# A change to a kernel

A Trainium2 kernel in Tile for eight cores. Each change is traced through the code before it is run; then its result is given, and at the end why.

## The inputs

From the reference program:

~~~python
kernel_name = 'mk_conv_preact_d2_conv_nchw128_485cb5'
~~~

The reference program's inputs, by name, type and shape, before any split over the cores:

~~~text
x: bfloat16 [16, 128, 128, 128]
L0_conv_w_in: bfloat16 [256, 128]
L0_conv_b_in: bfloat16 [256]
L0_conv_kg_w1: bfloat16 [256, 256]
L0_conv_kg_b1: bfloat16 [256]
L0_conv_kg_w2: bfloat16 [2304, 256]
L0_conv_kg_b2: bfloat16 [2304]
L0_conv_w_out: bfloat16 [128, 256]
L0_conv_b_out: bfloat16 [128]
L1_conv_freq_mask: bfloat16 [1, 128, 1, 1]
L1_conv_amp_w: bfloat16 [128, 128]
L1_conv_amp_b: bfloat16 [128]
L1_conv_phase_w: bfloat16 [128, 128]
L1_conv_phase_b: bfloat16 [128]
~~~

## The kernel

This version passes the check below.

~~~python
import numpy as np
from concourse import mybir, bass
from concourse.libnrt import PhysicalAddress, get_dma_mask_from_physical
from concourse.replica_groups import logical_to_physical_core_id
BF = mybir.dt.bfloat16
F32 = mybir.dt.float32
AF = mybir.ActivationFunctionType
ALU = mybir.AluOpType
AX = mybir.AxisListType
ET = mybir.EngineType
NI, C, HID, NT = 16, 128, 256, 9
RPC, W = 16, 128
PX = RPC * W
NB, NU = 2, 12
GN_EPS = 1e-5
ALL8 = [list(range(8))]
BATCHES = [(0, 2), (2, 5), (5, 10), (10, 16)]
RING = 10
def input_shard_spec():
    return {}
def _constants():
    k = np.arange(128)
    ang = 2 * np.pi * (((k[:, None] + 64) * k[None, :]) % 128) / 128
    p1 = np.cos(ang).astype(np.float32)
    q1 = np.sin(ang).astype(np.float32)
    grp = (k[:, None] // 4 == k[None, :] // 4).astype(np.float32) / (32.0 * RPC * W)
    eye = np.eye(128, dtype=np.float32)
    base = np.stack([p1, q1, grp, eye], 1)
    border = np.zeros((8, 128, 4 * 8 + 252), np.float32)
    mask = np.zeros((8, 128, 2), np.float32)
    for r in range(8):
        mask[r, :, 0] = float(r > 0)
        mask[r, :, 1] = float(r < 7)
        for dy in range(3):
            for dx in range(3):
                t = dy * 3 + dx
                def val(h, w):
                    hh, ww = 16 * r + h + dy - 1, w + dx - 1
                    return 0.0 if (0 <= hh < 128 and 0 <= ww < 128) else -1.0
                for h in range(16):
                    for j, w in enumerate((0, 127)):
                        border[r, t, (h // 8) * 16 + (h % 2) * 8 + (h % 8 // 2) * 2 + j] = val(h, w) * (1 - 2 * (h % 2))
                for w in range(1, 127):
                    border[r, t, 32 + w - 1] = val(0, w)
                    border[r, t, 158 + w - 1] = -val(15, w)
    return base, border, mask
def kernel(tc, ins, outs):
    nc = tc.nc
    ins = {k: v[tuple(slice(None) for _ in v.shape)] for k, v in ins.items()}
    x, out = ins["x"], outs[0]
    base_np, border_np, mask_np = _constants()
    base_d = nc.inline_tensor(base_np, name="cbase")
    border_d = nc.inline_tensor(border_np, name="cborder")
    mask_d = nc.inline_tensor(mask_np, name="cmask")
    pid = nc.partition_id()
    from contextlib import ExitStack
    with ExitStack() as es:
        P = lambda name, bufs, **kw: es.enter_context(tc.tile_pool(name=name, bufs=bufs, **kw))
        cp = P("const", 1)
        wk = P("work", 2)
        sm = P("small", 2)
        pc = P("pc", 5, space=bass.MemoryType.PSUM)
        po = P("po", 2, space=bass.MemoryType.PSUM)
        ps = P("ps", 1, space=bass.MemoryType.PSUM)
        dp = P("dram", 1, space=bass.MemoryType.DRAM)
        def small(shape, dt, name, tag=None, bufs=None):
            kw = {} if bufs is None else {"bufs": bufs}
            return sm.tile(shape, dt, name=name, tag=tag or name, **kw)
        def psmall(name):
            return ps.tile([128, 512], F32, name=name, tag="ps")
        E_TOP, E_BOT = ((pid + 7) % 8) * RPC + RPC - 1, ((pid + 1) % 8) * RPC
        xt = {}
        def load_x(i, eng, halo=True):
            xt[i] = cp.tile([128, 18, W], BF, name=f"x{i}", tag="xr", bufs=RING)
            eng.dma_start(out=xt[i][:, 1:17, :], in_=x[i, :, bass.ds(pid * RPC, RPC), :])
            if halo:
                load_halo(i, eng)
        def load_halo(i, eng):
            eng.dma_start(out=xt[i][:, 0, :], in_=x[i, :, bass.ds(E_TOP, 1), :].rearrange("c h w -> c (h w)"))
            eng.dma_start(out=xt[i][:, 17, :], in_=x[i, :, bass.ds(E_BOT, 1), :].rearrange("c h w -> c (h w)"))
        def where(i):
            for bi, (a, b) in enumerate(BATCHES):
                if a <= i < b:
                    return bi, i - a
        lst = [small([128, b - a, 3], F32, f"lst{a}", tag=f"lst{a}", bufs=1) for a, b in BATCHES]
        def xflat(i):
            return xt[i][:, 1:17, :].rearrange("p h w -> p (h w)")
        def stat_sum(i):
            bi, j = where(i)
            junk = wk.tile([128, PX], BF, name=f"jk{i}", tag="e")[:] if i < 2 else xflat(i)
            nc.vector.tensor_scalar(out=junk, in0=xflat(i), scalar1=1.0, scalar2=0.0, op0=ALU.mult, op1=ALU.add, accum_out=lst[bi][:, j, 0:1])
        def stat_sq(i, k, dve=False):
            bi, j = where(i)
            v = xflat(i)[:, k * 1024:(k + 1) * 1024]
            acc_ = lst[bi][:, j, 1 + k:2 + k]
            if dve:
                junk = wk.tile([128, PX], BF, name=f"jk{i}_{k}", tag="e")
                nc.vector.scalar_tensor_tensor(out=junk[:, 0:1024], in0=v, scalar=1.0, in1=v, op0=ALU.mult, op1=ALU.mult, accum_out=acc_)
            else:
                junk = wk.tile([128, 1024], BF, name=f"ja{i}_{k}", tag="jq", bufs=1)
                nc.scalar.activation(out=junk[:], in_=v, func=AF.Square, accum_out=acc_)
        batch_ev = {}
        def batch_exchange(bi):
            a, b = BATCHES[bi]
            n = b - a
            every = small([128, 8, n, 3], F32, f"ev_b{bi}", tag="ev", bufs=1)
            with tc.collective(replica_groups=ALL8, shared_outs=[every[:]], sems=1) as cc:
                cc.remote_dma_broadcast_einops(every[:].rearrange("p r n k -> p r (n k)"), lst[bi][:].rearrange("p n k -> p (n k)"), remote_sem=cc.sems[0], repeat="R p f -> S p R f")
                cc.wait_inc(cc.sems[0], 16, acquire=[every[:]])
            batch_ev[bi] = every
        I32 = mybir.dt.int32
        clock = [0]
        due = {}
        chains = []
        def defer(k, f):
            due.setdefault(clock[0] + k, []).append(f)
        def run_slot(fs):
            clock[0] += 1
            for f in due.pop(clock[0], []):
                f()
            for f in fs:
                f()
        def tick():
            while chains:
                if next(chains[0], "end") != "end":
                    return
                chains.pop(0)
        def finish_chains():
            while chains:
                tick()
        def drain():
            while due:
                run_slot(())
            finish_chains()
        def rsqrt_of_var(y, g0, g1, name, n):
            v = small([128, n, 1], F32, f"v_{name}", tag=f"v{n}")
            t = small([128, n, 1], F32, f"rt_{name}", tag=f"rt{n}")
            nc.vector.tensor_tensor(out=v[:], in0=g0, in1=g0, op=ALU.mult)
            yield
            nc.vector.tensor_tensor(out=v[:], in0=g1, in1=v[:], op=ALU.subtract)
            yield
            nc.vector.tensor_scalar(out=v[:], in0=v[:], scalar1=0.0, scalar2=GN_EPS, op0=ALU.max, op1=ALU.add)
            yield
            nc.vector.tensor_scalar(out=t[:].bitcast(I32), in0=v[:].bitcast(I32), scalar1=1, scalar2=None, op0=ALU.logical_shift_right)
            yield
            nc.vector.tensor_scalar(out=y[:].bitcast(I32), in0=t[:].bitcast(I32), scalar1=-1.0, scalar2=float(0x5F3759DF), op0=ALU.mult, op1=ALU.add)
            yield
            for _ in range(3):
                nc.vector.tensor_tensor(out=t[:], in0=y[:], in1=y[:], op=ALU.mult)
                yield
                nc.vector.scalar_tensor_tensor(out=t[:], in0=t[:], scalar=-0.5, in1=v[:], op0=ALU.mult, op1=ALU.mult)
                yield
                nc.vector.scalar_tensor_tensor(out=y[:], in0=t[:], scalar=1.5, in1=y[:], op0=ALU.add, op1=ALU.mult)
                yield
        man = es.enter_context(tc.manual_schedule(engines={ET.PE, ET.Activation, ET.DVE, ET.Pool, ET.SP}))
        load_x(0, nc.sync, halo=False)
        load_x(1, nc.sync, halo=False)
        base = cp.tile([128, 4, 128], F32, name="base")
        nc.scalar.dma_start(out=base[:], in_=base_d[:, :, :])
        win = wk.tile([128, 2, C], BF, name="win", tag="yb0")
        nc.scalar.dma_start(out=win[:], in_=ins["L0_conv_w_in"].rearrange("(h o) c -> o h c", h=2))
        w1 = wk.tile([128, 2, HID], BF, name="w1", tag="yb0")
        nc.scalar.dma_start(out=w1[:], in_=ins["L0_conv_kg_w1"].rearrange("(h o) c -> o h c", h=2))
        w2 = []
        for h in range(2):
            w2.append(wk.tile([128, NT, HID], BF, name=f"w2_{h}", tag="wt"))
            nc.gpsimd.dma_start(out=w2[h][:], in_=ins["L0_conv_kg_w2"].rearrange("(h o t) j -> o h t j", h=2, t=NT)[:, h])
        vec = cp.tile([128, 8], BF, name="vec")
        for j, (nm, n) in enumerate([("L0_conv_b_in", 2), ("L0_conv_kg_b1", 2)]):
            nc.scalar.dma_start(out=vec[:, 2 * j:2 * j + 2], in_=ins[nm].rearrange("(h p) -> p h", h=2))
        binr = cp.tile([16, HID], BF, name="binr")
        nc.gpsimd.dma_start(out=binr[:], in_=ins["L0_conv_b_in"].rearrange("(a n) -> a n", a=1).broadcast_to((16, HID)))
        def load_b2(name, eng):
            t = small([16, 2304], BF, f"b2r_{name}", tag="bk", bufs=1)
            eng.dma_start(out=t[:], in_=ins["L0_conv_kg_b2"].rearrange("(a n) -> a n", a=1).broadcast_to((16, 2304)))
            return t
        b2r0 = load_b2("b0", nc.gpsimd)
        load_halo(0, nc.sync)
        border_f = wk.tile([128, 284], F32, name="border_f", tag="x1", bufs=3)
        nc.sync.dma_start(out=border_f[:], in_=border_d[bass.ds(pid, 1), :, :].rearrange("a p f -> p (a f)"))
        mask = cp.tile([128, 2], F32, name="mask")
        nc.sync.dma_start(out=mask[:], in_=mask_d[bass.ds(pid, 1), :, :].rearrange("a p f -> p (a f)"))
        for j, nm in enumerate(["L0_conv_b_out", "L1_conv_amp_b", "L1_conv_phase_b"]):
            nc.sync.dma_start(out=vec[:, 4 + j:5 + j], in_=ins[nm].rearrange("(p a) -> p a", a=1))
        nc.sync.dma_start(out=vec[:, 7:8], in_=ins["L1_conv_freq_mask"].rearrange("a c b d -> c (a b d)"))
        wout = wk.tile([128, 2, HID], BF, name="wout", tag="x1", bufs=3)
        nc.sync.dma_start(out=wout[:, 0, :], in_=ins["L0_conv_w_out"])
        nc.sync.dma_start(out=wout[:, 1, 0:128], in_=ins["L1_conv_amp_w"])
        nc.sync.dma_start(out=wout[:, 1, 128:256], in_=ins["L1_conv_phase_w"])
        ones = cp.tile([128, 128], BF, name="ones")
        nc.vector.memset(ones[:], 1.0)
        warm = small([128, 1], F32, "warm", bufs=1)
        nc.scalar.activation(out=warm[:], in_=ones[:, 0:1], func=AF.Mish)
        bkT = [cp.tile([128, HID], BF, name=f"bkT{j}") for j in range(3)]
        for j in range(3):
            nc.vector.memset(bkT[j][:], 0.0)
        identb = cp.tile([128, 128], BF, name="identb")
        nc.vector.tensor_copy(out=identb[:], in_=base[:, 3, :])
        def transpose_blocks(dst, blocks, name, eng):
            pt = pc.tile([128, 4, 128], BF, name=name, tag="pc")
            n = len(blocks)
            for j in range(n):
                nc.tensor.transpose(pt[:, j, :], blocks[j], identb[:])
            if eng is nc.scalar:
                nc.scalar.copy(out=dst, in_=pt[:, 0:n, :])
            else:
                nc.vector.tensor_copy(out=dst, in_=pt[:, 0:n, :])
        winT = cp.tile([128, 2, 128], BF, name="winT")
        w1T = cp.tile([128, 4, 128], BF, name="w1T")
        w2T = cp.tile([128, 36, 128], BF, name="w2T")
        woutT = cp.tile([128, 2, 128], BF, name="woutT")
        stat_sum(0)
        stat_sq(0, 0)
        transpose_blocks(winT[:], [win[:, h, :] for h in range(2)], "twin", nc.vector)
        transpose_blocks(w1T[:], [w1[:, oh, jh * 128:(jh + 1) * 128] for jh in range(2) for oh in range(2)], "tw1", nc.vector)
        stat_sq(0, 1)
        stat_sum(1)
        stat_sq(1, 0)
        stat_sq(1, 1, dve=True)
        batch_exchange(0)
        for i in range(2, 5):
            load_x(i, nc.gpsimd)
        load_halo(1, nc.gpsimd)
        w2b = [w2[h][:, t, jh * 128:(jh + 1) * 128] for h in range(2) for jh in range(2) for t in range(NT)]
        for g in range(9):
            transpose_blocks(w2T[:, 4 * g:4 * g + 4, :], w2b[4 * g:4 * g + 4], f"tw2{g}", nc.scalar)
        w2v = w2T[:].rearrange("p (h jh t) o -> p jh t h o", jh=2, t=NT)
        vf = cp.tile([128, 8], F32, name="vf")
        nc.vector.tensor_copy(out=vf[:], in_=vec[:])
        border = cp.tile([128, 284], BF, name="border")
        nc.vector.tensor_copy(out=border[:], in_=border_f[:])
        s_all = cp.tile([128, NI], F32, name="s_all")
        kd = {bi: dp.tile([b - a, NU, HID], BF, name=f"kd{a}") for bi, (a, b) in enumerate(BATCHES) if bi}
        bkd = {bi: dp.tile([b - a, NT, HID], BF, name=f"bkd{a}") for bi, (a, b) in enumerate(BATCHES) if bi}
        bps = {}
        def hidden(bi):
            a, b = BATCHES[bi]
            n = b - a
            nm = f"b{bi}"
            every = batch_ev[bi]
            pg = psmall(f"pg_{nm}")
            nc.tensor.matmul(pg[:, 0:24 * n], lhsT=base[:, 2, :], rhs=every[:].rearrange("p r n k -> p (r n k)"), start=True, stop=True)
            red = small([128, n, 1], F32, f"red_{nm}", tag=f"red{n}")
            nc.vector.tensor_reduce(out=red[:, :, 0], in_=every[:, :, :, 0].rearrange("p r n -> p n r"), axis=AX.X, op=ALU.add)
            g = small([128, n, 3], F32, f"g_{nm}", tag=f"g{n}")
            nc.vector.tensor_reduce(out=g[:], in_=pg[:, 0:24 * n].rearrange("p (r n k) -> p n k r", r=8, k=3), axis=AX.X, op=ALU.add)
            nc.vector.tensor_tensor(out=g[:, :, 1:2], in0=g[:, :, 1:2], in1=g[:, :, 2:3], op=ALU.add)
            s = small([128, n, 1], F32, f"s_{nm}", tag=f"s{n}")
            if bi == 0:
                for _ in rsqrt_of_var(s, g[:, :, 0:1], g[:, :, 1:2], nm, n):
                    pass
            else:
                chains.append(rsqrt_of_var(s, g[:, :, 0:1], g[:, :, 1:2], nm, n))
                for _ in range(3):
                    yield
                finish_chains()
            zf = small([128, n, 1], F32, f"zf_{nm}", tag=f"zf{n}")
            nc.vector.scalar_tensor_tensor(out=zf[:], in0=red[:], scalar=1.0 / (8 * PX), in1=g[:, :, 0:1], op0=ALU.mult, op1=ALU.subtract)
            z = small([128, n, 1], BF, f"z_{nm}", tag=f"z{n}")
            nc.vector.tensor_tensor(out=z[:], in0=zf[:], in1=s[:], op=ALU.mult)
            yield
            pp = psmall(f"pp_{nm}")
            for h in range(2):
                nc.tensor.matmul(pp[:, h * n:(h + 1) * n], lhsT=winT[:, h, :], rhs=z[:, :, 0], start=True, stop=True)
            pooled = small([128, 2, n], BF, f"pl_{nm}", tag=f"pl{n}")
            for h in range(2):
                nc.vector.tensor_scalar(out=pooled[:, h, :], in0=pp[:, h * n:(h + 1) * n], scalar1=vf[:, h:h + 1], scalar2=None, op0=ALU.add)
            zm = small([128, n, 1], BF, f"zm_{nm}", tag=f"zm{n}")
            nc.vector.scalar_tensor_tensor(out=zm[:], in0=g[:, :, 0:1], scalar=-1.0, in1=s[:], op0=ALU.mult, op1=ALU.mult)
            nc.vector.tensor_copy(out=s_all[:, a:b], in_=s[:, :, 0])
            yield
            ph = psmall(f"ph_{nm}")
            for oh in range(2):
                for jh in range(2):
                    nc.tensor.matmul(ph[:, oh * n:(oh + 1) * n], lhsT=w1T[:, jh * 2 + oh, :], rhs=pooled[:, jh, :], start=(jh == 0), stop=(jh == 1))
            yield ph, zm
        def shifted_bias(bi, zm):
            n = BATCHES[bi][1] - BATCHES[bi][0]
            pb = psmall(f"pb_b{bi}")
            nc.tensor.matmul(pb[0:n, 0:HID], lhsT=zm[:, :, 0], rhs=winT[:].rearrange("p h o -> p (h o)"), start=True, stop=True)
            bp = small([16, HID], BF, f"bp_b{bi}", tag="bp", bufs=1)
            nc.vector.tensor_tensor(out=bp[0:n, :], in0=pb[0:n, 0:HID], in1=binr[0:n, :], op=ALU.add)
            bps[bi] = bp
        def batch(bi):
            a, b = BATCHES[bi]
            n = b - a
            nm = f"b{bi}"
            for r in hidden(bi):
                if r is None:
                    yield
            ph, zm = r
            hcx = small([128, 2, n], BF, f"hcx_{nm}", tag=f"hcx{n}")
            for h in range(2):
                nc.vector.tensor_scalar(out=hcx[:, h, :], in0=ph[:, h * n:(h + 1) * n], scalar1=vf[:, 2 + h:3 + h], scalar2=0.0, op0=ALU.add, op1=ALU.max)
            b2r = load_b2(nm, nc.gpsimd)
            yield
            shifted_bias(bi, zm)
            yield
            ksb = small([16, NU, HID], BF, f"ksb_{nm}", tag="ksb", bufs=1)
            b2v = b2r[:].rearrange("p (o t) -> p t o", t=NT)
            for t0 in range(0, NT, 2):
                nt = min(2, NT - t0)
                pk = psmall(f"pk_{nm}_{t0}")
                for jh in range(2):
                    nc.tensor.matmul(pk[0:n, 0:nt * HID], lhsT=hcx[:, jh, :], rhs=w2v[:, jh, t0:t0 + nt], start=(jh == 0), stop=(jh == 1))
                o = t0 if t0 < 6 else t0 + 3
                nc.vector.tensor_tensor(out=ksb[0:n, o:o + nt, :], in0=pk[0:n, 0:nt * HID].rearrange("p (t o) -> p t o", t=nt), in1=b2v[0:n, t0:t0 + nt, :], op=ALU.add)
                yield
            bk = small([16, NT, HID], BF, f"bk_{nm}", tag="bk", bufs=1)
            for q, o in enumerate((0, 3, 9)):
                nc.vector.tensor_tensor(out=bk[0:n, 3 * q:3 * q + 3], in0=ksb[0:n, o:o + 3], in1=bps[bi][0:n, :].rearrange("p (a o) -> p a o", a=1).broadcast_to((n, 3, HID)), op=ALU.mult)
                yield
            nc.sync.dma_start(out=bkd[bi][:], in_=bk[0:n, :, :])
            winograd(ksb[0:n], nm)
            nc.sync.dma_start(out=kd[bi][:], in_=ksb[0:n])
            yield
        def winograd(k, nm):
            n = k.shape[0]
            e02 = small([128, 3, HID], BF, f"e02_{nm}", tag="e02", bufs=1)
            nc.vector.tensor_tensor(out=e02[0:n], in0=k[:, 0:3], in1=k[:, 9:12], op=ALU.add)
            nc.vector.tensor_tensor(out=k[:, 6:9], in0=e02[0:n], in1=k[:, 3:6], op=ALU.subtract)
            nc.vector.tensor_tensor(out=k[:, 3:6], in0=e02[0:n], in1=k[:, 3:6], op=ALU.add)
            nc.vector.tensor_scalar(out=k[:, 3:9], in0=k[:, 3:9], scalar1=0.5, scalar2=None, op0=ALU.mult)
        kbs = {}
        b2d = b2r0[0:1, :].rearrange("p (o t) -> p t o", t=NT)
        def kernel_bias(pts, k, t0, nt):
            nc.tensor.matmul(pts[k][:, 0:nt * HID], lhsT=ones[0:1, :], rhs=b2d[:, t0:t0 + nt, :], start=True, stop=False)
        def direct(i, hb, pts=None, tap_engines="vvvvv"):
            kb = kbs[i] = wk.tile([128, NU, HID], BF, name=f"kb{i}", tag="kb", bufs=1)
            for k, t0 in enumerate(range(0, NT, 2)):
                nt = min(2, NT - t0)
                if pts is None:
                    pt = psmall(f"pk{i}_{t0}")
                    kernel_bias([pt], 0, t0, nt)
                else:
                    pt = pts[k]
                for jh in range(2):
                    nc.tensor.matmul(pt[:, 0:nt * HID], lhsT=hb[:, jh, :], rhs=w2v[:, jh, t0:t0 + nt], start=False, stop=(jh == 1))
                o = t0 if t0 < 6 else t0 + 3
                src = pt[:, 0:nt * HID].rearrange("p (t o) -> p t o", t=nt)
                if tap_engines[k] == "v":
                    nc.vector.tensor_copy(out=kb[:, o:o + nt], in_=src)
                else:
                    nc.scalar.copy(out=kb[:, o:o + nt], in_=src)
                yield
            bk = small([16, NT, HID], BF, f"bk{i}", tag="ksb", bufs=1)
            bpv = bps[0][0:2, :].rearrange("p (a o) -> p a o", a=1).broadcast_to((2, 3, HID))
            for o in (0, 3, 9):
                nc.vector.tensor_tensor(out=bk[0:2, min(o, 6):min(o, 6) + 3, :], in0=kb[0:2, o:o + 3], in1=bpv, op=ALU.mult)
                if i:
                    yield
            nc.sync.dma_start(out=bkT[i][0:NT, :], in_=bk[i:i + 1, :, :])
            winograd(kb[:], f"d{i}")
            yield
            if i == 0:
                weight_tensor(0)
            yield
        wts, biases = {}, {}
        def load_kernels(i):
            bi, j = where(i)
            kbs[i] = wk.tile([128, NU, HID], BF, name=f"kb{i}", tag="kb", bufs=1)
            nc.gpsimd.dma_start(out=kbs[i][:], in_=kd[bi][j:j + 1].broadcast_to((128, NU, HID)))
            nc.gpsimd.dma_start(out=bkT[i % 3][0:NT, :], in_=bkd[bi][j])
        def weight_tensor(i):
            kb = kbs[i]
            ws = wk.tile([128, HID], BF, name=f"ws{i}", tag="ws")
            nc.vector.tensor_scalar(out=ws[:], in0=winT[:].rearrange("p h o -> p (h o)"), scalar1=s_all[:, i:i + 1], scalar2=None, op0=ALU.mult)
            wt = wts[i] = wk.tile([128, NU, HID], BF, name=f"wt{i}", tag="wt")
            eng = nc.vector if i in (0, 1, 2, 3, 5, 6, 10) else nc.gpsimd
            for sl in ((slice(0, 128), slice(128, 256)) if i == 0 else (slice(0, 256),)):
                eng.tensor_tensor(out=wt[:, :, sl], in0=kb[:, :, sl], in1=ws[:, sl].rearrange("p (a o) -> p a o", a=1).broadcast_to((128, NU, sl.stop - sl.start)), op=ALU.mult)
        def weight_bias(i):
            pbias = psmall(f"pbias{i}")
            for h in range(2):
                nc.tensor.matmul(pbias[:, h:h + 1], lhsT=bkT[i % 3][:, h * 128:(h + 1) * 128], rhs=ones[:, 0:1], start=True, stop=True)
            bias = biases[i] = small([128, 2], F32, f"bias{i}", tag="bias")
            nc.vector.tensor_copy(out=bias[:], in_=pbias[:, 0:2])
        ds = {}
        def xform_tiles(i):
            if i not in ds:
                ds[i] = (wk.tile([128, 16, W], BF, name=f"e{i}", tag="e"), wk.tile([128, 2, 8, W], BF, name=f"d{i}", tag="d"))
        def xform_e(i, half):
            xform_tiles(i)
            if half == 0:
                nc.vector.tensor_scalar(out=xt[i][:, 0, :], in0=xt[i][:, 0, :], scalar1=mask[:, 0:1], scalar2=None, op0=ALU.mult)
            else:
                nc.vector.tensor_scalar(out=xt[i][:, 17, :], in0=xt[i][:, 17, :], scalar1=mask[:, 1:2], scalar2=None, op0=ALU.mult)
            a = 8 * half
            nc.vector.tensor_tensor(out=ds[i][0][:, a:a + 8, :], in0=xt[i][:, a:a + 8, :], in1=xt[i][:, a + 2:a + 10, :], op=ALU.subtract)
        def xform_d(i, u, eng):
            xform_tiles(i)
            eng.tensor_tensor(out=ds[i][1][:, u], in0=xt[i][:, 2:17:2, :], in1=xt[i][:, 1:16:2, :], op=ALU.subtract if u else ALU.add)
        hs = {}
        pend = []
        def flush_mish():
            while pend:
                i, b, h, yb = pend.pop()
                nc.scalar.activation(out=yb[:], in_=yb[:], func=AF.Mish, bias=biases[i][:, h:h + 1], scale=1.0)
                hs[i, b, h] = yb
        def output_row(yb, u, pt, sd):
            if u == 0:
                nc.vector.tensor_tensor(out=yb[:, 0:8:2, :], in0=pt[:], in1=sd[u][:], op=ALU.add)
            else:
                nc.vector.tensor_tensor(out=yb[:, 1:8:2, :], in0=sd[u][:], in1=pt[:], op=ALU.subtract)
            tick()
        def conv(i, b, h, fill=()):
            wt, (de, d12) = wts[i], ds[i]
            rows = {0: de[:, 8 * b:8 * b + 8:2, :], 3: de[:, 8 * b + 1:8 * b + 8:2, :], 1: d12[:, 0, 4 * b:4 * b + 4, :], 2: d12[:, 1, 4 * b:4 * b + 4, :]}
            hsl = slice(h * 128, (h + 1) * 128)
            yb = wk.tile([128, 8, W], BF, name=f"yb{i}_{b}_{h}", tag=f"yb{h}")
            bkt = bkT[i % 3][:, hsl]
            m = {}
            for n, u in enumerate((1, 2, 0, 3)):
                pt = pc.tile([128, 4, W], F32, name=f"pc{i}_{b}_{h}_{u}", tag="pc")
                last = 2 if u in (1, 2) else None
                for k, dx in enumerate((1, 0, 2)):
                    lo, hi = max(0, 1 - dx), W - max(0, dx - 1)
                    nc.tensor.matmul(pt[:, :, lo:hi], lhsT=wt[:, u * 3 + dx, hsl], rhs=rows[u][:, :, lo + dx - 1:hi + dx - 1], start=(k == 0), stop=(k == last))
                if u in (1, 2):
                    m[u] = wk.tile([128, 4, W], BF, name=f"m{i}_{b}_{h}_{u}", tag=f"m{u}")
                    nc.scalar.copy(out=m[u][:], in_=pt[:])
                else:
                    par = 0 if u == 0 else 1
                    if u == 0 and b == 0:
                        nc.tensor.matmul(pt[:, 0, 1:W - 1], lhsT=bkt, rhs=border[:, 32:158], start=False, stop=False)
                    if u == 3 and b == NB - 1:
                        nc.tensor.matmul(pt[:, 3, 1:W - 1], lhsT=bkt, rhs=border[:, 158:284], start=False, stop=False)
                    nc.tensor.matmul(pt[:, :, 0:W:W - 1], lhsT=bkt, rhs=border[:, b * 16 + par * 8:b * 16 + par * 8 + 8].rearrange("p (a b) -> p a b", a=4), start=False, stop=True)
                    defer(1, lambda u=u, pt=pt: output_row(yb, u, pt, sd))
                if u == 0:
                    flush_mish()
                    sd = {0: wk.tile([128, 4, W], BF, name=f"s{i}_{b}_{h}", tag="s"), 3: wk.tile([128, 4, W], BF, name=f"t{i}_{b}_{h}", tag="t")}
                    nc.vector.tensor_tensor(out=sd[0][:], in0=m[1][:], in1=m[2][:], op=ALU.add)
                    tick()
                    nc.vector.tensor_tensor(out=sd[3][:], in0=m[1][:], in1=m[2][:], op=ALU.subtract)
                    tick()
                run_slot(fill[n])
            pend.append((i, b, h, yb))
        x1s, acc = {}, {}
        def outproj(i, b, j):
            if b == 0 and j == 0:
                x1s[i] = wk.tile([128, PX], BF, name=f"x1_{i}", tag="x1", bufs=3)
                acc[i] = small([128, 2, 4], F32, f"acc{i}", tag="acc", bufs=4)
            q = 2 * b + j
            pt = po.tile([128, 512], F32, name=f"po{i}_{q}", tag="po")
            for h in range(2):
                nc.tensor.matmul(pt[:], lhsT=woutT[:, h, :], rhs=hs[i, b, h][:].rearrange("p a b -> p (a b)")[:, j * 512:(j + 1) * 512], start=(h == 0), stop=(h == 1))
            x1 = x1s[i][:, q * 512:(q + 1) * 512]
            def residual():
                nc.vector.scalar_tensor_tensor(out=x1, in0=pt[:], scalar=vf[:, 4:5], in1=xt[i][:, 1 + 4 * q:5 + 4 * q, :].rearrange("p a b -> p (a b)"), op0=ALU.add, op1=ALU.add, accum_out=acc[i][:, 0, q:q + 1])
                tick()
            def square():
                junk = wk.tile([128, 512], BF, name=f"jq{i}_{q}", tag="jq", bufs=1)
                nc.scalar.activation(out=junk[:], in_=x1, func=AF.Square, accum_out=acc[i][:, 1, q:q + 1])
            defer(1, residual)
            defer(2, square)
        evs = {}
        class Gather:
            def __init__(self, i):
                self.i = i
                self.every = small([128, 8, 2, 4], F32, f"evg{i}", tag="evg", bufs=3)
                self.cm = tc.collective(replica_groups=ALL8, shared_outs=[self.every[:]], sems=1)
                self.cc = self.cm.__enter__()
            def run(self):
                cc, i, every = self.cc, self.i, self.every
                cc.remote_dma_broadcast_einops(every[:].rearrange("p r k q -> p r (k q)"), acc[i][:].rearrange("p k q -> p (k q)"), remote_sem=cc.sems[0], repeat="R p f -> S p R f")
                cc.wait_inc(cc.sems[0], 16, acquire=[every[:]])
                evs[i] = every
                self.cm.__exit__(None, None, None)
        class Output:
            def __init__(self, j):
                self.j, self.np = j, 4
                self.rv = [wk.tile([128, 7, PX // 2], BF, name=f"rv{j}_{b}", tag="recv", bufs=3) for b in range(NB)]
                self.cm = tc.collective(replica_groups=ALL8, shared_outs=[t[:] for t in self.rv], sems=self.np, stream="out", alternate_barrier_sems=True)
                self.cc = self.cm.__enter__()
            def send(self, y):
                cc, rv, j, n = self.cc, self.rv, self.j, self.np
                w = PX // n
                piece = lambda b: rv[b * w // (PX // 2)][:, :, b * w % (PX // 2):b * w % (PX // 2) + w]
                for arm in tc.SwitchCoreId([ET.Pool, ET.SP], n=128):
                    r = arm.logical % 8
                    if r == 0:
                        cc.wait_entry_barrier(synchronizes=[t[:] for t in rv])
                        nc.sync.dma_start(out=out[j, :, 0:RPC, :].rearrange("c h w -> c (h w)"), in_=y[:])
                        for b in range(n):
                            cc.wait_inc(cc.sems[b], 7 * 8, acquire=[piece(b)])
                            o = out[j, :, RPC:128, :].rearrange("c (r h) w -> c r (h w)", r=7)[:, :, b * w:(b + 1) * w]
                            nc.sync.dma_start(out=o, in_=piece(b))
                    else:
                        tgt = logical_to_physical_core_id(arm.logical - r, arm.pa.node_id)
                        pa = PhysicalAddress.from_phys(tgt, node_id=arm.pa.node_id)
                        m = get_dma_mask_from_physical(arm.pa.phys, tgt)
                        bits = [b for b in range(16) if m >> b & 1][:8]
                        for b in range(n):
                            cc.remote_dma(piece(b)[:, r - 1, :], y[:, b * w:(b + 1) * w], remote_sem=cc.sems[b], pid=pa.pnc, routing_id=pa.rid, dma_engine_mask=sum(1 << b for b in bits))
                self.cm.__exit__(None, None, None)
        l1 = {}
        def prep_chain(i):
            pg = psmall(f"pg_g{i}")
            nc.tensor.matmul(pg[:, 0:64], lhsT=base[:, 2, :], rhs=evs[i][:].rearrange("p r k q -> p (r k q)"), start=True, stop=True)
            g = small([128, 1, 2], F32, f"gg{i}", tag="gg")
            nc.vector.tensor_reduce(out=g[:, 0, :], in_=pg[:, 0:64].rearrange("p (r k q) -> p k r q", r=8, k=2), axis=AX.XY, op=ALU.add)
            s = small([128, 1, 1], F32, f"sg{i}", tag="s1")
            yield
            yield from rsqrt_of_var(s, g[:, :, 0:1], g[:, :, 1:2], f"g{i}", 1)
            sm_ = small([128, 1], F32, f"smn{i}", tag="smn")
            nc.vector.tensor_tensor(out=sm_[:], in0=s[:, 0, :], in1=g[:, 0, 0:1], op=ALU.mult)
            yield
            m1 = small([128, 128], BF, f"m1_{i}", tag="m1")
            nc.vector.tensor_scalar(out=m1[:], in0=mT[:], scalar1=s[:, 0, :], scalar2=None, op0=ALU.mult)
            l1[i] = (m1, sm_)
        def prep1(i):
            chains.append(prep_chain(i))
        def prep2(i):
            finish_chains()
            m1, sm_ = l1[i]
            pb = psmall(f"pb1_{i}")
            nc.tensor.matmul(pb[:, 0:1], lhsT=mT[:], rhs=sm_[:], start=True, stop=True)
            b1 = small([128, 1], F32, f"b1_{i}", tag="b1")
            l1[i] = (m1, b1)
            defer(1, lambda: nc.vector.tensor_tensor(out=b1[:], in0=c1[:], in1=pb[:, 0:1], op=ALU.subtract))
        def layer1(i, q):
            m1, b1 = l1[i]
            x1 = x1s[i][:, q * 512:(q + 1) * 512]
            pt = po.tile([128, 512], F32, name=f"pl{i}_{q}", tag="po")
            nc.tensor.matmul(pt[:], lhsT=m1[:], rhs=x1, start=True, stop=True)
            r = wk.tile([128, 512], BF, name=f"r{i}_{q}", tag="r")
            def add():
                nc.vector.tensor_tensor(out=x1, in0=r[:], in1=x1, op=ALU.add)
                tick()
            defer(1, lambda: nc.scalar.activation(out=r[:], in_=pt[:], func=AF.Relu, bias=b1[:], scale=1.0))
            defer(2, add)
        mT = cp.tile([128, 128], F32, name="mT")
        c1 = cp.tile([128, 1], F32, name="c1")
        def static_l1():
            awpf = wk.tile([128, 4, 128], F32, name="awpf", tag="x1", bufs=3)
            nc.vector.tensor_copy(out=awpf[:, 0:2, :], in_=wout[:, 1, :].rearrange("p (a n) -> p a n", a=2))
            t1 = awpf[:, 2:4, :]
            transpose_blocks(woutT[:], [wout[:, 0, h * 128:(h + 1) * 128] for h in range(2)], "twout", nc.vector)
            yield
            pm = psmall("pm1")
            for a in range(2):
                nc.tensor.matmul(pm[:, a * 128:(a + 1) * 128], lhsT=awpf[:, a, :], rhs=base[:, a, :], start=True, stop=True)
            nc.vector.tensor_scalar(out=t1.rearrange("p a n -> p (a n)"), in0=pm[:, 0:256], scalar1=vf[:, 7:8], scalar2=1.0 / 128, op0=ALU.mult, op1=ALU.mult)
            yield
            pm = psmall("pm2")
            for a in range(2):
                nc.tensor.matmul(pm[:, 0:128], lhsT=base[:, a, :], rhs=t1[:, a, :], start=(a == 0), stop=(a == 1))
            nc.vector.tensor_copy(out=mT[:], in_=pm[:, 0:128])
            abpb = cp.tile([128, 2], F32, name="abpb")
            nc.vector.tensor_scalar(out=abpb[:, 0:1], in0=vf[:, 5:6], scalar1=1.0 / 128, scalar2=None, op0=ALU.mult)
            nc.vector.tensor_scalar(out=abpb[:, 1:2], in0=vf[:, 6:7], scalar1=-1.0 / 128, scalar2=None, op0=ALU.mult)
            yield
            pm = psmall("pm3")
            for a in range(2):
                nc.tensor.matmul(pm[:, 0:1], lhsT=base[:, a, :], rhs=abpb[:, a:a + 1], start=(a == 0), stop=(a == 1))
            nc.vector.tensor_copy(out=c1[:], in_=pm[:, 0:1])
            yield
        F = lambda f, *a: (lambda: f(*a))
        xform_d(0, 0, nc.vector)
        xform_d(0, 1, nc.vector)
        xform_e(0, 0)
        xform_e(0, 1)
        pts = [pc.tile([128, 512], F32, name=f"pk0_{k}", tag="pc") for k in range(5)]
        for k, t0 in enumerate(range(0, NT, 2)):
            kernel_bias(pts, k, t0, min(2, NT - t0))
        for i in range(2, 5):
            for k in range(2):
                stat_sq(i, k)
        for r in hidden(0):
            pass
        ph, zm = r
        hb = []
        for img in range(2):
            hb.append(cp.tile([128, 2, 128], BF, name=f"hb{img}"))
            for h in range(2):
                nc.vector.tensor_scalar(out=hb[img][:, h, :], in0=ph[:, 2 * h + img:2 * h + img + 1].broadcast_to((128, 128)), scalar1=vf[:, 2 + h:3 + h], scalar2=0.0, op0=ALU.add, op1=ALU.max)
        shifted_bias(0, zm)
        d0 = direct(0, hb[0], pts, "vsvsv")
        for _ in range(5):
            next(d0)
        for _ in d0:
            pass
        for i in range(2, 5):
            stat_sum(i)
        gathers = {}
        def open_stats(i):
            gathers[i] = Gather(i)
        def exchange_stats(i):
            gathers[i].run()
        def send(i):
            Output(i).send(x1s[i])
        from collections import defaultdict
        plan = [defaultdict(list) for _ in range(NI)]
        def put(i, s, *fs):
            if i < NI:
                plan[i][s].extend(fs)
        def put_steps(i, s, make, n):
            box = []
            def step():
                if not box:
                    box.append(make())
                next(box[0], None)
            for k in range(n):
                put(i + (s + k) // 16, (s + k) % 16, step)
            return i + (s + n) // 16, (s + n) % 16
        def put_stat(i, s, j):
            put(i, s, F(stat_sum, j), F(stat_sq, j, 0))
            put(i, s + 1, F(stat_sq, j, 1))
        put(0, 0, F(batch_exchange, 1))
        put(0, 0, lambda: [load_x(j, nc.sync) for j in range(5, 8)])
        put(1, 0, lambda: [load_x(j, nc.sync) for j in range(8, 10)])
        put(0, 3, F(weight_bias, 0))
        put_steps(0, 2, lambda: direct(1, hb[1], None, "sssss"), 10)
        put_steps(0, 6, static_l1, 4)
        put(0, 12, F(weight_tensor, 1))
        put(0, 14, F(weight_bias, 1))
        li, ls = put_steps(0, 6, lambda: batch(1), 17)
        put(1, 8, F(load_kernels, 2))
        put(1, 15, F(weight_tensor, 2), F(weight_bias, 2), F(load_kernels, 3))
        put_stat(0, 14, 5)
        put_stat(1, 2, 6)
        put_stat(1, 6, 7)
        put_stat(1, 13, 8)
        put_stat(2, 2, 9)
        put_steps(2, 15, lambda: batch(2), 17)
        put(3, 15, F(load_kernels, 5))
        put_stat(4, 2, 10)
        put_stat(4, 10, 11)
        put_stat(5, 2, 12)
        put_stat(5, 10, 13)
        put_stat(6, 2, 14)
        put_stat(7, 2, 15)
        put_steps(7, 15, lambda: batch(3), 17)
        put(8, 15, F(load_kernels, 10))
        for i in range(NI):
            p = i - 1
            if i > 0:
                put(i, 4, F(outproj, p, 1, 0))
                put(i, 5, F(outproj, p, 1, 1))
            if i > 1:
                put(i, 3, F(prep2, i - 2))
                for k, s in enumerate((6, 7, 8, 9)):
                    put(i, s, F(layer1, i - 2, k))
            if i > 0:
                put(i, 8, F(exchange_stats, p))
                i > 1 and put(i, 12, F(send, i - 2))
                put(i, 15, F(prep1, p))
            if i == 2:
                put(i, 12, F(batch_exchange, 2))
            if i == 7:
                put(i, 12, F(batch_exchange, 3))
            if i + 1 < NI:
                put(i, 8, F(xform_d, i + 1, 0, nc.gpsimd), F(xform_d, i + 1, 1, nc.gpsimd))
                put(i, 10, F(xform_e, i + 1, 0))
                put(i, 13, F(xform_e, i + 1, 1))
            put(i, 12, F(open_stats, i))
            put(i, 12, F(outproj, i, 0, 0))
            put(i, 13, F(outproj, i, 0, 1))
            if 1 <= i and i + 9 < NI:
                put(i, 13, F(load_x, i + 9, nc.sync))
            if i in (2, 4, 5, 9):
                put(i, 5, F(weight_tensor, i + 1))
                put(i, 6, F(weight_bias, i + 1))
            elif 2 <= i < NI - 1:
                put(i, 0, F(weight_tensor, i + 1))
                put(i, 1, F(weight_bias, i + 1))
            if 1 < i and i + 2 < NI and i not in (3, 8):
                put(i, 8, F(load_kernels, i + 2))
        for i in range(NI):
            for k, (b, h) in enumerate(((0, 0), (0, 1), (1, 0), (1, 1))):
                conv(i, b, h, [plan[i][4 * k + n] for n in range(4)])
        p = NI - 1
        run_slot(())
        prep2(p - 1)
        flush_mish()
        outproj(p, 1, 0)
        outproj(p, 1, 1)
        run_slot(())
        run_slot(())
        exchange_stats(p)
        for q in range(4):
            layer1(p - 1, q)
            run_slot(())
        drain()
        send(p - 1)
        prep1(p)
        finish_chains()
        prep2(p)
        drain()
        for q in range(4):
            layer1(p, q)
            run_slot(())
        drain()
        send(p)
~~~

## The check

Each version is built for the chip and then run in the instruction-level simulator with its race detector on. The run must end, and the outputs must be finite and agree with the reference within bounds. A version can fail by a data race, a semaphore race, a deadlock, NaN or inf, wrong values, a read of memory that it has not written, or a refusal by the build. The simulator fills memory that was never written with NaN and refuses most reads of bytes that still belong to an earlier tile. Tile gives a tile its slot at its first write; tiles of one tag take their slots in the order in which the code first writes them, while other ready work may be reordered; a deadlock over slots is found when the kernel is built.

## Change 1, to the kernel above

~~~diff
--- before.py
+++ after.py
@@ -373,7 +373,7 @@
             pbias = psmall(f"pbias{i}")
             for h in range(2):
                 nc.tensor.matmul(pbias[:, h:h + 1], lhsT=bkT[i % 3][:, h * 128:(h + 1) * 128], rhs=ones[:, 0:1], start=True, stop=True)
-            bias = biases[i] = small([128, 2], F32, f"bias{i}", tag="bias")
+            bias = biases[i] = small([128, 2], F32, f"bias{i}", tag="bias", bufs=4)
             nc.vector.tensor_copy(out=bias[:], in_=pbias[:, 0:2])
         ds = {}
         def xform_tiles(i):
@@ -506,7 +506,7 @@
             sm_ = small([128, 1], F32, f"smn{i}", tag="smn")
             nc.vector.tensor_tensor(out=sm_[:], in0=s[:, 0, :], in1=g[:, 0, 0:1], op=ALU.mult)
             yield
-            m1 = small([128, 128], BF, f"m1_{i}", tag="m1")
+            m1 = small([128, 128], BF, f"m1_{i}", tag="m1", bufs=3)
             nc.vector.tensor_scalar(out=m1[:], in0=mT[:], scalar1=s[:, 0, :], scalar2=None, op0=ALU.mult)
             l1[i] = (m1, sm_)
         def prep1(i):
@@ -516,7 +516,7 @@
             m1, sm_ = l1[i]
             pb = psmall(f"pb1_{i}")
             nc.tensor.matmul(pb[:, 0:1], lhsT=mT[:], rhs=sm_[:], start=True, stop=True)
-            b1 = small([128, 1], F32, f"b1_{i}", tag="b1")
+            b1 = small([128, 1], F32, f"b1_{i}", tag="b1", bufs=3)
             l1[i] = (m1, b1)
             defer(1, lambda: nc.vector.tensor_tensor(out=b1[:], in0=c1[:], in1=pb[:, 0:1], op=ALU.subtract))
         def layer1(i, q):
@@ -524,7 +524,7 @@
             x1 = x1s[i][:, q * 512:(q + 1) * 512]
             pt = po.tile([128, 512], F32, name=f"pl{i}_{q}", tag="po")
             nc.tensor.matmul(pt[:], lhsT=m1[:], rhs=x1, start=True, stop=True)
-            r = wk.tile([128, 512], BF, name=f"r{i}_{q}", tag="r")
+            r = wk.tile([128, 512], BF, name=f"r{i}_{q}", tag="r", bufs=3)
             def add():
                 nc.vector.tensor_tensor(out=x1, in0=r[:], in1=x1, op=ALU.add)
                 tick()
@@ -623,50 +623,50 @@
         put_stat(1, 6, 7)
         put_stat(1, 13, 8)
         put_stat(2, 2, 9)
-        put_steps(2, 15, lambda: batch(2), 17)
-        put(3, 15, F(load_kernels, 5))
+        put_steps(3, 1, lambda: batch(2), 17)
+        put(4, 1, F(load_kernels, 5))
         put_stat(4, 2, 10)
         put_stat(4, 10, 11)
         put_stat(5, 2, 12)
         put_stat(5, 10, 13)
         put_stat(6, 2, 14)
         put_stat(7, 2, 15)
-        put_steps(7, 15, lambda: batch(3), 17)
-        put(8, 15, F(load_kernels, 10))
+        put_steps(8, 1, lambda: batch(3), 17)
+        put(9, 1, F(load_kernels, 10))
         for i in range(NI):
             p = i - 1
             if i > 0:
                 put(i, 4, F(outproj, p, 1, 0))
                 put(i, 5, F(outproj, p, 1, 1))
             if i > 1:
-                put(i, 3, F(prep2, i - 2))
-                for k, s in enumerate((6, 7, 8, 9)):
+                put(i, 6, F(prep2, i - 2))
+                for k, s in enumerate((8, 9, 10, 11)):
                     put(i, s, F(layer1, i - 2, k))
             if i > 0:
                 put(i, 8, F(exchange_stats, p))
-                i > 1 and put(i, 12, F(send, i - 2))
-                put(i, 15, F(prep1, p))
+                i > 1 and put(i, 14, F(send, i - 2))
+                put(i, 13, F(prep1, p))
             if i == 2:
-                put(i, 12, F(batch_exchange, 2))
+                put(i, 14, F(batch_exchange, 2))
             if i == 7:
-                put(i, 12, F(batch_exchange, 3))
+                put(i, 14, F(batch_exchange, 3))
             if i + 1 < NI:
                 put(i, 8, F(xform_d, i + 1, 0, nc.gpsimd), F(xform_d, i + 1, 1, nc.gpsimd))
                 put(i, 10, F(xform_e, i + 1, 0))
                 put(i, 13, F(xform_e, i + 1, 1))
-            put(i, 12, F(open_stats, i))
+            put(i, 14, F(open_stats, i))
             put(i, 12, F(outproj, i, 0, 0))
             put(i, 13, F(outproj, i, 0, 1))
             if 1 <= i and i + 9 < NI:
                 put(i, 13, F(load_x, i + 9, nc.sync))
             if i in (2, 4, 5, 9):
-                put(i, 5, F(weight_tensor, i + 1))
-                put(i, 6, F(weight_bias, i + 1))
+                put(i, 11 if i in (4, 9) else 5, F(weight_tensor, i + 1))
+                put(i, 12 if i in (4, 9) else 6, F(weight_bias, i + 1))
             elif 2 <= i < NI - 1:
                 put(i, 0, F(weight_tensor, i + 1))
                 put(i, 1, F(weight_bias, i + 1))
             if 1 < i and i + 2 < NI and i not in (3, 8):
-                put(i, 8, F(load_kernels, i + 2))
+                put(i, 12 if i in (4, 9) else 8, F(load_kernels, i + 2))
         for i in range(NI):
             for k, (b, h) in enumerate(((0, 0), (0, 1), (1, 0), (1, 1))):
                 conv(i, b, h, [plan[i][4 * k + n] for n in range(4)])
~~~

### Trace

1. The diff, hunk by hunk.
   - `weight_bias`: tag "bias" goes from the pool's 2 slots to 4 ([128, 2] F32).
   - `prep_chain`: tag "m1" goes from 2 to 3 slots.
   - `prep2`: tag "b1" goes from 2 to 3 slots.
   - `layer1`: tag "r" goes from 2 to 3 slots.
   - Plan: `batch(2)` starts at (3,1) instead of (2,15), with `load_kernels(5)` at (4,1). `batch(3)` starts at (8,1), with `load_kernels(10)` at (9,1).
   - Loop: `prep2` moves from slot 3 to 6, `layer1` from 6..9 to 8..11, `send` from 12 to 14, `prep1` from 15 to 13, `batch_exchange` 2 and 3 from 12 to 14, and `open_stats` from 12 to 14.
   - For i in (4, 9): `weight_tensor` moves from slot 5 to 11, `weight_bias` from 6 to 12, and `load_kernels` from 8 to 12. For i in (2, 5), weight work stays at 5 and 6.
   - The PSUM tags touched by moved work are "ps" (1 slot) and "po" (2 slots).

2. Space. The additions per partition are two more "bias" slots of 8 bytes, one "m1" of 256 bytes, one "b1" of 4 bytes and one "r" of 1024 bytes. Even with padding, growth is small. The SBUF total is not formed here. PSUM is unchanged at 5 + 2 + 1 = 8 banks.

3. Is the batch data ready at the new times? `batch` for bi != 0 yields 3 times around its chain, 2 more in `hidden`, then 1 after hcx, 1 after the bias, 5 taps, 3 for bk and 1 at the end: 16 yields. Step index 15 therefore issues `nc.sync.dma_start(out=kd[bi][:], ...)`. For batch 2 that is (3, 1+15) = (4,0), and `load_kernels(5)` at (4,1) follows. For batch 3 it is (9,0), and (9,1) follows. The DRAM tile carries the dependency.

4. The `kb` tag has one slot. kb4 is read by `weight_tensor(4)` at (3,0), and kb5 is first written at (4,1), read at (4,11), with kb6 first written at (4,12). kb9 is read at (8,0), kb10 is written at (9,1), read at (9,11), and kb11 is written at (9,12). Every last reader is traced before the next first write, so this rotation closes.

5. Does `send` still follow the last add? `layer1(i-2, 3)` at slot 11 defers Relu to 12 and `add` to 13. `run_slot` runs due work before the slot's own list, and `send` is at 14. The x1 tile of image i first gets data in `residual` at slot 13 of image i, and its predecessor x1 of image i-3 was sent at slot 14 of image i-1. Both orders hold in the text.

6. Do collectives nest? `Gather(i)` is entered at (i,14) and run at (i+1,8). At (2,14) the list order is `send`, `batch_exchange`, `open_stats`, with the gather of image 1 already closed at (2,8). The same holds at (7,14). `open_stats(15)` is at (15,14), before the tail's `exchange_stats(p)`. The order is the same as before the change.

7. The "po" tag. `layer1` takes slots 8, 9, 10, 11 and `outproj` 4, 5, 12, 13. Each reader is due one slot later, before that slot's matmul. Two buffers never require an evacuation traced later than the next writer.

8. The "ps" tag, one slot, now with `prep2` at 6. `prep2` writes `pb` with `nc.tensor.matmul(pb[:, 0:1], ...)`, but its reader is deferred: `defer(1, lambda: nc.vector.tensor_tensor(out=b1[:], in0=c1[:], in1=pb[:, 0:1], op=ALU.subtract))`. It is traced at the start of the next slot. Is any other "ps" tile used in between, later in slot 6's list?

9. Slot 6 of image 2, in order of `put`: the loop body places `put(i, 6, F(prep2, i - 2))` first, then, because 2 is in (2, 4, 5, 9) and not in (4, 9), `put(i, 12 if i in (4, 9) else 6, F(weight_bias, i + 1))`. No earlier entry separates them (`put_stat(2, 2, 9)` uses slots 2 and 3). The slot runs `prep2(0)`, then `weight_bias(3)`.

10. Is `prep2(0)` valid there? `prep1(0)` is at (1,13), after `exchange_stats(0)` at (1,8), and `finish_chains()` sets `l1[0]`. It issues the matmul into `pb1_0`, taking the only "ps" slot.

11. `weight_bias(3)` then takes `pbias3 = psmall(...)`, issues two matmuls into it, and emits `nc.vector.tensor_copy(out=bias[:], in_=pbias[:, 0:2])`. Only at slot 7 does `due.pop` emit the subtract that reads `pb1_0`.

12. The waits this makes:
   - the `pbias3` matmul needs the "ps" slot, so it waits for the release of `pb1_0`, whose last accessor is the subtract;
   - the subtract is on VectorE after the `tensor_copy` of `pbias3`;
   - that `tensor_copy` waits for the `pbias3` matmul.
   
   This is a cycle.

13. Could VectorE run the subtract first? The code opens `tc.manual_schedule(engines={ET.PE, ET.Activation, ET.DVE, ET.Pool, ET.SP})`, which puts DVE and PE under the written order, and the Trainium skill gives VectorE's queue as strict FIFO. So the subtract cannot pass the copy. Could `b1` be computed without `pb`? Its `in1` is `pb[:, 0:1]`, so no. Could the second tile use another bank? `ps = P("ps", 1, ...)` with tag "ps" gives one slot, and `psmall` passes no `bufs`.

14. Did slot 3 avoid this? With `prep2` at slot 3 and `weight_bias` at 6 or 1, the subtract came at slot 4, and a "ps" user sharing slot 3 could only be a batch step, which was put earlier and so ran before `prep2`. The move to 6 is what creates the pair. At (3,6), batch(2)'s step precedes `prep2(1)` and reads its own tile in the step, so image 3 is clear. Image 4 has its bias at 12, clear. Image 5 repeats the fault: `prep2(3)` then `weight_bias(6)` in slot 6. Image 9 is clear.

15. Remaining places. The added slots for "bias", "m1", "b1" and "r" only loosen rotation. `prep1` at 13 is five slots behind the `exchange_stats` at 8, so `evs[p]` exists when its chain is first ticked. These produce no fault.

16. Weighing. One certain fault stands: a circular wait over the single "ps" PSUM slot at image 2, slot 6, recurring at image 5. It depends on no timing, since each engine's order is fixed by the text. It should be met when slots are resolved during the build, before any value is computed. The forecast is a deadlock.

Verdict before the run: it deadlocks (chance of passing: 4 in 100).

### Result

The version deadlocked.

~~~text
concourse.bass_interp.DeadlockException: Deadlock detected!
Tile pbias3_1035 (needed by I-1036, InstMatmult from kernel.py::375) is waiting for a slot of tag 'ps' of pool 'ps' (bufs=1); all of that tag's slots are held by pb1_0_1032.
If the tiles on a line above must be live at the same time, raise bufs= for their tag or give some of them another tag.
Core 0, ins I-1037, InstMatmult from kernel.py::375 deadlocked waiting for instruction I-1036, InstMatmult from kernel.py::375 to start in instruction I-1037
Core 0, ins I-1039, InstTensorCopy from kernel.py::377 deadlocked waiting for instruction I-1037, InstMatmult from kernel.py::375 to complete in instruction I-1039
Core 0, ins I-1039, InstTensorCopy from kernel.py::377 deadlocked waiting for instruction I-1036, InstMatmult from kernel.py::375 to complete in instruction I-1039
Core 0, ins I-1041, InstMatmult from kernel.py::418 deadlocked waiting for instruction I-1037, InstMatmult from kernel.py::375 to start in instruction I-1041
Core 0, ins I-1042, InstMatmult from kernel.py::418 deadlocked waiting for instruction I-1041, InstMatmult from kernel.py::418 to start in instruction I-1042
Core 0, ins I-1043, InstMatmult from kernel.py::418 deadlocked waiting for instruction I-1042, InstMatmult from kernel.py::418 to start in instruction I-1043
Core 0, ins I-1044, InstMatmult from kernel.py::428 deadlocked waiting for instruction I-1043, InstMatmult from kernel.py::418 to start in instruction I-1044
Core 0, ins I-1044, InstMatmult from kernel.py::428 deadlocked waiting for instruction I-1041, InstMatmult from kernel.py::418 to start in instruction I-1044
Core 0, ins I-1044, InstMatmult from kernel.py::428 deadlocked waiting for instruction I-1042, InstMatmult from /opt
~~~

## Trying a fix

Steps 9 to 12 found this. The message's `pbias3` is the tile of `weight_bias(3)` (kernel.py::375), and `pb1_0`, from `prep2(0)`, holds the one `ps` slot. Images 2 and 5 need `weight_bias` after slot 7's due subtract; one printed number moves both.

~~~diff
--- before.py
+++ after.py
@@ -662,5 +662,5 @@
             if i in (2, 4, 5, 9):
                 put(i, 11 if i in (4, 9) else 5, F(weight_tensor, i + 1))
-                put(i, 12 if i in (4, 9) else 6, F(weight_bias, i + 1))
+                put(i, 12 if i in (4, 9) else 7, F(weight_bias, i + 1))
             elif 2 <= i < NI - 1:
                 put(i, 0, F(weight_tensor, i + 1))
~~~

At slot 7 `run_slot` emits the subtract that frees `pb1_0` before it runs `weight_bias`. No other `ps` user stands in slots 6 and 7 of images 2 and 5, and `finish_chains()` has emptied the chains. `bkT` and the bias are still ready before the next image, and no space is added. A second fault in the moved collectives or batch steps could have been hidden, but their orders recount cleanly, so a pass is likely. Chance of passing: 88 in 100.

The patched version passed the check.

The run confirms that moving `weight_bias` to slot 7 for images 2 and 5 removes the circular wait; it was not run on a chip. The patch cures the fault for the check and keeps every move of the change. It gives up one slot of the lead that the bias of images 3 and 6 has over its first use. The run tests both images together, so the repeat at image 5 is not shown alone.

## Why change 1 failed

The rule that decides the case is that a tile of a one-slot tag gives up its slot only after its last reader, so neither that reader nor anything written before it on its engine, whose order is kept, may wait for the next tile's first write. Here the `tensor_copy` of `pbias3` is written ahead of the subtract on VectorE and waits for that write. It comes from `ps = P("ps", 1, ...)`, `tc.manual_schedule` and the message. Before the change, `prep2` in slot 3 had its subtract emitted at slot 4, ahead of `weight_bias` in slot 6.

On a chip. The build stops while the instructions are being ordered, so no program exists and nothing reaches a chip.

On a chip. The build stops while the instructions are being ordered, so no program exists and nothing reaches a chip.

The trace in hindsight. The trace reached the real cause, and steps 9 to 12 decided it. The recount agrees on 16 yields, `kd` for batch 2 written at (4,0) and for batch 3 at (9,0), and 5 + 2 + 1 banks.

Step 13 took the meaning of `tc.manual_schedule` without a printed definition; the deadlock fits a kept order, in which the subtract does not pass the copy. The repeat in step 14, at image 5, was not run on its own, because the patched version moves `weight_bias` in both images. That version keeps the other moves, so its pass also closes the po, kb and collective questions of steps 4 to 7 for the check.

To carry over. When a step that fills a one-slot PSUM tag and defers its reader is moved to another slot of a manually ordered plan, list every other user of that tag in the new slot, for each image and in `put` order, up to the point where the deferred reader is written.
